# A change to a kernel

A Trainium2 kernel in raw Bass. Each change is traced through the code before it is run; then its result is given, and at the end why.

## The inputs

From the reference program:

~~~python
kernel_name = 'mk_hybrid_d1_jaxref_r8_0af0e0'
~~~

The reference program's inputs, by name, type and shape:

~~~text
L0_attn_a_x: float32 [2, 2048, 128]
L0_attn_a_w_a: float32 [128, 128]
L0_attn_a_w_x: float32 [128, 128]
L0_attn_a_w_out: float32 [128, 64]
L0_attn_a_mat_v_real: float32 [64, 64]
L0_attn_a_mat_v_imag: float32 [64, 64]
L0_attn_a_last_hidden_real: float32 [64]
L0_attn_a_last_hidden_imag: float32 [64]
L0_attn_b_W_qkv: float32 [384, 128]
L0_attn_b_W_out: float32 [128, 128]
L0_ffn_norm_weight: float32 [128]
L0_ffn_router_weight: float32 [16, 128]
L0_ffn_router_bias: float32 [16]
L0_ffn_fc1_weight: float32 [16, 512, 128]
L0_ffn_fc1_bias: float32 [16, 512]
L0_ffn_fc2_weight: float32 [16, 128, 512]
L0_ffn_fc2_bias: float32 [16, 128]
~~~

## The kernel

This version passes the check below. Parts that the changes do not touch are left out, as marked.

~~~python
from contextlib import ExitStack
import concourse.bass as bass
from concourse import mybir
F32 = mybir.dt.float32
BF16 = mybir.dt.bfloat16
F16 = mybir.dt.float16
I32 = mybir.dt.int32
U32 = mybir.dt.uint32
ALU = mybir.AluOpType
ACT = mybir.ActivationFunctionType
AX = mybir.AxisListType
P = 128
# ... lines 13 to 15 left out
        self.engine, self.sem, self.n = engine, sem, 0
# ... lines 17 to 21 left out
    def step(self, instruction):
        self.did(instruction)
        self.settle()
def build(nc, x, wa, wx, wo, vr, vi, vrT, viT, h0r, h0i, wqkvT, woutT, nw, rwT, rb, f1T, f1b, f2T, f2b, out):
    NB, LT, D = x.shape
    INNER = vr.shape[0]
    NTOK = NB * LT
    NT = NTOK // P
    TPG = 4
    NG = NT // TPG
    GW = TPG * P
    NK = LT // GW
# ... lines 34 to 45 left out
    with ExitStack() as ctx:
        def sb(name, shape, dt=F32):
            return ctx.enter_context(nc.sbuf_tensor(name, shape, dt))
        def sem(name):
            return ctx.enter_context(nc.semaphore(name))
        ps = ctx.enter_context(nc.psum_tensor("ps", [P, 8, GW], F32))
        xs = sb("xs", [P, NT, D])
        xT = sb("xT", [P, NTOK])
        tb = sb("tb", [P, NT, TW])
        tbf = tb[:, :, :].rearrange("p a b -> p (a b)")
        ident = sb("ident", [P, P])
        ones = sb("ones", [P, P])
# ... lines 58 to 69 left out
        arena = sb("arena", [P, 18440])
        off = [0]
        def carve(n):
            off[0] += n
            return arena[:, off[0] - n:off[0]]
# ... lines 75 to 83 left out
        sq = carve(4 * GW).rearrange("p (c t) -> p c t", c=4)
# ... lines 85 to 103 left out
        before = sb("before", [P, P], F16)
# ... lines 105 to 118 left out
        L = carve(GW)
        cnt = carve(GW)
        csg = carve(GW)
        even = csg
        exs = carve(GW)
        lesum = carve(2 * NE)
        rinv = carve(NT)
        smx = carve(NT)
        ident16 = carve(P // 2).bitcast(F16)
        gt, eq = (carve(GW // 2).bitcast(F16) for _ in range(2))
        cs16, cd16 = (carve(GW // 2).bitcast(F16) for _ in range(2))
        acc1 = arena[:, off[0]:off[0] + NT * D].rearrange("p (t w) -> p t w", w=D)
        G16 = carve(NE * CAP // 2).bitcast(F16).rearrange("p (e s) -> p e s", e=NE)
        RX = 8
        AHEAD = (RX - 1, RX - 2)
        XE = carve(RX * 2 * TW).rearrange("p (r h w) -> p r h w", r=RX, h=2)
        xeT = carve(2 * CAP).rearrange("p (r s) -> p r s", r=2)
        hT = carve(2 * FT * CAP).rearrange("p (r f s) -> p r f s", r=2, f=FT)
        yv = carve(2 * 2 * D).rearrange("p (r h w) -> p r h w", r=2, h=2)
        b2 = carve(NE * D).rearrange("p (e d) -> p e d", e=NE)
        le16 = carve(FIRST * 32).bitcast(F16)
        exsum = carve(NT * NE // 2).rearrange("p (t e) -> p t e", e=NE // 2)
        rsum = carve(NT)
        assert off[0] <= 18440
        HD = 8
        NH = D // HD
        wqkv = sb("wqkv", [P, 3, P])
# ... lines 146 to 158 stand in the diff
        wb_in = sem("wb_in")
        ND = 7
        NORMED = (0, NG, NG + ND, 2 * NG + ND)
        normed_pool, seg_in_pool = sem("normed_pool"), sem("seg_in_pool")
# ... lines 163 to 175 stand in the diff
        wf_in = [sem(f"wf_in{q}") for q in range(4)]
        router_in, b2_in, fb_in = sem("router_in"), sem("b2_in"), sem("fb_in")
        zeroed, tab_stored, cnt_stored, seg_in = sem("zeroed"), sem("tab_stored"), sem("cnt_stored"), sem("seg_in")
        xe_in = [sem(f"xe_in{r}") for r in range(RX)]
        scattered = [sem(f"scattered{i}") for i in range(2)]
# ... lines 181 to 183 left out
        x_ready_pool, cd_ready, ident16_ready = (sem(n) for n in ("x_ready_pool", "cd_ready", "ident16_ready"))
        base_in, mask_T = sem("base_in"), sem("mask_T")
        sum_ready, rsum_ready, prob_ready = sem("sum_ready"), sem("rsum_ready"), sem("prob_ready")
        HALF_NG = NG // 2
# ... lines 188 to 191 left out
        xe_T, xeT_ready, h_prod, h_ready, y_prod, y_ready, x_ready = (
            sem(n) for n in ("xe_T", "xeT_ready", "h_prod", "h_ready", "y_prod", "y_ready", "x_ready"))
# ... lines 194 to 200 left out
        consts = sem("consts")
        dstep, gstep = sem("dstep"), sem("gstep")
        vp_ready, root_ready = sem("vp_ready"), sem("root_ready")
        normed, transposed, xT_ready = sem("normed"), sem("transposed"), sem("xT_ready")
# ... lines 205 to 221 left out
        over_top = [lev[:, :, sum(LT >> i for i in range(1, TOP)):][:, :, 0:NTOP]]
# ... lines 223 to 227 left out
        def level_done(lv):
            return (NK - 1) * BY_BLOCK + lv
        U_CHUNKS = [(0, GW // 2), (GW // 2, GW // 2)] + [(k * GW, GW) for k in range(1, NK)]
# ... lines 231 to 245 left out
        def _(sp):
            for t, src in ((RT[0:64, 0:64], vrT), (RT[64:128, 64:128], vrT), (RT[0:64, 64:128], viT), (RT[64:128, 0:64], viT)):
                sp.dma_start(t, src).then_inc(inv_in, 16)
            for k in range(NK):
                load_x(sp, NK + k)
            sp.dma_start(waT[:, 0:2, :], wa).then_inc(wab_in, 16)
            sp.dma_start(waT[:, 2:4, :], wx).then_inc(wab_in, 16)
            for b in range(NB):
                sp.dma_start(XC[64 * b:64 * b + 64, 0, 0:1], h0r).then_inc(h0_in, 16)
                sp.dma_start(XC[64 * b:64 * b + 64, 1, 0:1], h0i).then_inc(h0_in, 16)
            for i in range(4):
                sp.dma_start(VV[:, i, :], vr if i < 2 else vi).then_inc(wo_in, 16)
            sp.wait_ge(consts, 2)
            for b in range(NB):
                sp.dma_start(MB[64 * b:64 * b + 64, 2, b, :], wo).then_inc(wo_in, 16)
            sp.dma_start(nwc[:, :], nw).then_inc(fb_in, 16)
            sp.dma_start(b1[:, :, :], f1b).then_inc(fb_in, 16)
            for c in range(NCH):
                sp.dma_start(rbc[c * NE:(c + 1) * NE, :], rb).then_inc(fb_in, 16)
            sp.dma_start(wqkv[:, :, :], wqkvT.rearrange("d (i n) -> d i n", i=3)).then_inc(wb_in, 16)
            sp.dma_start(wou[:, :], woutT).then_inc(wb_in, 16)
            sp.wait_ge(consts, 2)
            for i in range(2):
                sp.dma_start(rwp[:, i, i * NE:(i + 1) * NE], rwT).then_inc(router_in, 16)
            for q in range(4):
                e = slice(4 * q, 4 * q + 4)
                sp.dma_start(f1w[:, e, :], f1T[:, e, :]).then_inc(wf_in[q], 16)
                sp.dma_start(f2w[:, e, :, :], f2T[:, e, :, :]).then_inc(wf_in[q], 16)
            for g in range(NG):
                sp.dma_start(acc[1][g * GW:(g + 1) * GW, :].rearrange("(p r) w -> p (r w)", r=TPG), zero
                             ).then_inc(zeroed, 16)
            def feed(f):
                sp.wait_ge(x1_ready if f == 0 else x3_ready, NG)
                sp.dma_start(b2[:, :, :], f2b.partition_broadcast(P)).then_inc(b2_in, 16)
                for g in range(NG):
                    sp.dma_start((outf if f else acc[0])[g * GW:(g + 1) * GW, :].rearrange("(t p) w -> p t w", p=P),
                                 xs[:, g * TPG:(g + 1) * TPG, :]).then_inc(base_in, 16)
                sp.wait_ge(normed, NORMED[1 + 2 * f] + ND)
                sp.wait_ge(normed_pool, (NG - ND) * (f + 1))
                for q in range(4):
                    sp.dma_start(tab[f][q * 1024:(q + 1) * 1024, 0:D].rearrange("(t p) w -> p t w", p=P), tb[:, 8 * q:8 * q + 8, 0:D]
                                 ).then_inc(tab_stored, 16)
                sp.wait_ge(cnt_ready, f + 1)
                sp.dma_start(cntd[f][:, :], cnt).then_inc(cnt_stored, 16)
                sp.wait_ge(cnt_stored, 16 * (f + 1))
                for c in range(NSP):
                    spread_counts(sp, f, c, seg_in)
                store_gates(sp, f, 0)
                store_gates(sp, f, 1)
                if f:
                    sp.wait_ge(base_in, 16 * NG * 2)
                    sp.wait_ge(out_scattered, 32 * NE)
                    return
                sp.wait_ge(scattered[0], 32 * NE // 2)
                for g in range(NG):
                    sp.dma_start(xs[:, g * TPG:(g + 1) * TPG, :], acc[0][g * GW:(g + 1) * GW, :].rearrange("(t p) w -> p t w", p=P)
                                 ).then_inc(acc_in[g], 16)
                sp.wait_ge(scattered[1], 32 * NE // 2)
                for g in range(NG):
# ... lines 305 to 310 stand in the diff
            G = Count(pool, gstep)
            G.did(pool.memset(ident[:, :], 0.0))
            G.did(pool.memset(ones[:, :], 1.0))
            G.settle()
            pool.affine_select(out=ident[:, :], in_=ident[:, :], compare_op=ALU.not_equal, fill=1.0, base=0,
                               pattern=[[-1, P]], channel_multiplier=1).then_inc(consts, 1)
            pool.memset(zero, 0.0)
            pool.memset(MB, 0.0)
            pool.memset(rwp[:, :, :], 0.0).then_inc(consts, 1)
            pool.wait_ge(consts, 2)
            G.did(pool.memset(same[:, :], 0.0))
            G.did(pool.memset(ione[:, 0:31], 1))
            G.did(pool.memset(ione[:, 31:32], 0))
            G.did(pool.memset(ish[:, 31:32], 0))
            G.did(pool.iota(ish[:, 0:31].bitcast(I32), [[-1, 31]], base=30, channel_multiplier=0))
            G.did(pool.iota(srow[:, :], [[1, CAP]], base=0, channel_multiplier=0, allow_small_or_imprecise_dtypes=True))
            G.step(pool.iota(scol[:, :], [[P, 2]], base=0, channel_multiplier=1, allow_small_or_imprecise_dtypes=True))
            for d in range(-(NCH - 1), NCH):
                G.step(pool.affine_select(out=same[:, :], in_=same[:, :], compare_op=ALU.not_equal, fill=1.0, base=-NE * d,
                                          pattern=[[-1, P]], channel_multiplier=1))
            G.did(pool.tensor_scalar(big[:, :], same[:, :], 2.0 ** 114, None, ALU.mult))
            G.did(pool.tensor_scalar(half_less[:, :], same[:, :], -(2.0 ** 113), None, ALU.mult))
            G.did(pool.memset(cf[:, 1:2], -(CAP - 0.5) / NCH))
            G.did(pool.memset(cf[:, 2:3], -(CAP - 0.5) / NCH + (GW - DCOL) / 2))
            G.did(pool.affine_select(out=before[:, :], in_=same[:, :], compare_op=ALU.is_gt, fill=0.0, base=0,
                                     pattern=[[1, P]], channel_multiplier=-1))
            G.step(pool.tensor_copy(differ[:, :], ident[:, :]))
            pool.affine_select(out=differ[:, :], in_=differ[:, :], compare_op=ALU.not_equal, fill=-1.0, base=-1,
                               pattern=[[-1, P]], channel_multiplier=1).then_inc(consts, 1)
            G.step(pool.memset(sel[:, :, :], 0.0))
            for i in range(2):
                half = sel[:, i, i * NH:(i + 1) * NH]
                G.step(pool.affine_select(out=half, in_=ones[:, 0:NH], compare_op=ALU.is_ge, fill=0.0, base=0,
                                          pattern=[[-HD, NH]], channel_multiplier=1))
                last = pool.affine_select(out=half, in_=half, compare_op=ALU.is_ge, fill=0.0, base=HD - 1,
                                          pattern=[[HD, NH]], channel_multiplier=-1)
            last.then_inc(consts, 1)
            scratch = stage.rearrange("p j d -> p (j d)")
            def level(even, odd, B, n):
                t1 = scratch[:, 0:2 * n].rearrange("p (c t) -> p c t", c=2)
                t2 = scratch[:, 2 * n:4 * n].rearrange("p (c t) -> p c t", c=2)
                G.did(pool.tensor_tensor(t1, odd[:, 0:1, :].to_broadcast([P, 2, n]), even, ALU.mult))
                G.step(pool.tensor_tensor(t2, odd[:, 1:2, :].to_broadcast([P, 2, n]), even, ALU.mult))
                G.did(pool.tensor_tensor(B[:, 0, :], t1[:, 0, :], t2[:, 1, :], ALU.subtract))
                pool.tensor_tensor(B[:, 1, :], t1[:, 1, :], t2[:, 0, :], ALU.add).then_inc(lev_ready, 1)
                G.settle()
            for k in range(NK):
                pool.wait_ge(proj_used, k + 1)
                if k + 1 < NK:
# ... lines 360 to 377 left out
            def feed(f):
                pool.wait_ge(zeroed, 16 * NG)
                pool.wait_ge(normed, NORMED[1 + 2 * f] + 1)
                pool.tensor_copy(ident16, ident[:, :]).then_inc(ident16_ready, 1)
# ... lines 382 to 389 left out
                G.step(pool.tensor_tensor(exsum[:, :, 0:w], ex[:, :, 0:w], ex[:, :, w:2 * w], ALU.add))
                while w > 1:
                    w //= 2
                    last = pool.tensor_tensor(exsum[:, :, 0:w], exsum[:, :, 0:w], exsum[:, :, w:2 * w], ALU.add)
                    if w > 1:
                        G.step(last)
                last.then_inc(sum_ready, 1)
                pool.wait_ge(rsum_ready, f + 1)
                pool.tensor_tensor(ex, ex, rsum.rearrange("p (t e) -> p t e", e=1).to_broadcast([P, NT, NE]), ALU.mult
# ... lines 399 to 403 left out
                def gather(s):
                    e, h = divmod(s, 2)
                    if s == 0:
                        pool.wait_ge(idx_ready, 2 * f + 1)
                    elif s == 2 * FIRST:
# ... lines 409 to 412 left out
                    pool.indirect_dma_start(out=XE[:, e % RX, h, :], out_offset=None, in_=tab[f],
                                            in_offset=bass.IndirectOffsetOnAxis(ap=idx[:, i:i + 1], axis=0)
                                            ).then_inc(xe_in[e % RX], 16)
                def scatter(e):
# ... lines 417 to 420 left out
                    elif e >= 2:
                        pool.wait_ge(scattered[e % 2], 32 * (e // 2))
                    for h in range(2):
                        i = h * NE + e
                        pool.indirect_dma_start(out=outf if f else acc[e % 2],
                                                out_offset=bass.IndirectOffsetOnAxis(ap=idx[:, i:i + 1], axis=0),
                                                in_=yv[:, e % 2, h, :], in_offset=None, compute_op=ALU.add
# ... lines 428 to 445 left out
                for g in range(1, NG, 2):
                    t = slice(g * TPG, (g + 1) * TPG)
                    pool.wait_ge(acc_in[g], 32)
                    pool.tensor_tensor(xs[:, t, :], xs[:, t, :], acc1[:, t, :], ALU.add).then_inc(x_ready_pool, 1)
# ... lines 450 to 470 stand in the diff
            for t, src in ((Rm[0:64, 0:64], vr), (Rm[64:128, 64:128], vr), (Rm[0:64, 64:128], vi), (Rm[64:128, 0:64], vi)):
                act.dma_start(t, src).then_inc(inv_in, 16)
            for k in range(NK):
                load_x(act, k)
            act.wait_ge(consts, 1)
            nc.scalar.activation(s_rt[:, 0:1], ident[:, 0:1], ACT.Sqrt)
# ... lines 477 to 481 left out
            def keep_xT(run, n, g):
                act.wait_ge(transposed, run * NG + n + 1)
                nc.scalar.activation(xT[:, g * GW:(g + 1) * GW], ps[:, 7, :], ACT.Copy).then_inc(xT_ready, 1)
            done = [0]
            def inverse(upto):
                while done[0] < min(upto, len(UNITS)):
                    i, part = UNITS[done[0]]
                    if part == "form":
                        act.wait_ge(nw_Y, i + 1)
                        nc.scalar.activation(Zm[:, :], ps[:, 6, 0:P], ACT.Copy,
                                             scale=PAIRS[i] ** 2 / 4 if i < N_PAIR else 1.0).then_inc(nw_Z, 1)
                    elif part == "square":
                        act.wait_ge(nw_mid, i + 1)
                        nc.scalar.activation(PX[:, :, :], ps[:, 4, 0:2 * P].rearrange("p (a d) -> p a d", a=2), ACT.Copy
                                             ).then_inc(nw_PX, 1)
                    else:
                        act.wait_ge(nw_X, i + 1)
                        nc.scalar.activation(XX[:, 0, :], ps[:, 5, 0:P], ACT.Copy).then_inc(nw_new, 1)
                        act.wait_ge(nw_XT, i + 1)
                        nc.scalar.activation(XX[:, 1, :], ps[:, 4, 0:P], ACT.Copy).then_inc(nw_newT, 1)
# ... lines 502 to 510 left out
            for b in range(NB):
                inverse(AT_FIRST - 1 + b)
                keep_xT(0, b, b * NK)
            for k in range(NK):
# ... lines 515 to 517 left out
                for i, raw in enumerate((av[:, :, k * GW:(k + 1) * GW], XC[:, :, 1 + k * GW:1 + (k + 1) * GW])):
                    act.wait_ge(projected, 2 * k + i + 1)
                    nc.scalar.activation(raw, ps[:, 2 * i:2 * i + 2, :], ACT.Copy).then_inc(raw_ready, 1)
                    inverse(at + 2 * i + 1)
                    if k + 1 < NK:
                        keep_xT(0, 2 * (k + 1) + i, i * NK + k + 1)
# ... lines 524 to 529 left out
            roots(NK - 1)
            inverse(len(UNITS))
            act.wait_ge(nw_newT, N_PAIR + N_LAST + 1)
            lo_, hi_ = slice(0, 64), slice(64, 128)
            for to, frm, scale in ((BD[lo_, 0, lo_], XX[lo_, 1, lo_], 1.0), (BD[hi_, 0, hi_], XX[hi_, 1, hi_], 1.0),
                                   (BD[lo_, 1, lo_], XX[lo_, 1, hi_], 1.0), (BD[hi_, 1, hi_], XX[hi_, 1, lo_], -1.0),
                                   (BD[lo_, 2, lo_], XX[lo_, 1, hi_], -1.0), (BD[hi_, 2, hi_], XX[hi_, 1, lo_], 1.0)):
                last = nc.scalar.activation(to, frm, ACT.Copy, scale=scale)
            last.then_inc(bd_ready, 1)
            act.wait_ge(mt_prod, 1)
            for b, r in enumerate((lo_, hi_)):
                nc.scalar.activation(MB[r, 0, b, :], ps[r, 7, 0:D], ACT.Copy)
                last = nc.scalar.activation(MB[r, 1, b, :], ps[r, 7, D:2 * D], ACT.Copy, scale=-1.0)
            last.then_inc(mt_ready, 1)
            for n in range(2 * NK):
                act.wait_ge(ao_ready, n + 1)
                nc.scalar.activation(xrows[:, :, 2 * n:2 * n + 2, :], ps[:, n, :].rearrange("p (t b d) -> p b t d", t=2, b=NB),
                                     ACT.Copy).then_inc(x1_ready, 1)
            def feed(f):
# ... lines 549 to 551 left out
                for n in range(NG):
                    act.wait_ge(transposed, run * NG + n + 1)
                    nc.scalar.activation(xT[:, n * GW:(n + 1) * GW], ps[:, 6 + n % 2, :], ACT.Copy, scale=nwc[:, 0:1]
                                         ).then_inc(xT_ready, 1)
# ... lines 556 to 570 left out
                nc.scalar.activation(cd16.rearrange("p (e t) -> p e t", e=NE)[:, :, 0:31],
                                     ps[:, 3, :].rearrange("p (e t) -> p e t", e=NE)[:, :, 0:31], ACT.Copy).then_inc(cd_ready, 1)
# ... lines 573 to 588 left out
                    j = n * TPG + t
                    last = nc.scalar.activation(stage[:, (n % 2) * TPG + t, :], xs[:, j, :], ACT.Identity,
                                                scale=s_r[:, j:j + 1], bias=s_d[:, j:j + 1])
                last.then_inc(normed, 1)
            act.wait_ge(shift_ready, 1)
# ... lines 594 to 605 stand in the diff
                    act.wait_ge(ready, n)
                nc.scalar.activation(ex, ps[:, bank, :], ACT.Relu, scale=-1.0).then_inc(neg, 1)
                act.wait_ge(neg, n + 1)
                nc.scalar.activation(ex, ex, ACT.Exp, scale=-1.0).then_inc(exped, 1)
            def spread(n):
# ... lines 611 to 613 left out
                nc.scalar.activation(rd[:, n % 2, :, :, :],
                                     rden.rearrange("p (t a h) -> p t a h", t=TPG, a=1).to_broadcast([P, TPG, HD, NH]), ACT.Copy
                                     ).then_inc(rd_ready, 1)
            def keep_spread(n):
                act.wait_ge(rep_prod, n + 1)
# ... lines 619 to 648 stand in the diff
            feed(1)
        @block.tensor
        def _(pe):
            pe.wait_ge(consts, 1)
            def transposes(run, n, tiles):
# ... lines 654 to 658 left out
                if run * NG + n >= (2 if run else 1):
                    pe.wait_ge(xT_ready, run * NG + n - (1 if run else 0))
                for t in range(TPG):
                    last = nc.tensor.transpose(ps[:, bank, t * P:(t + 1) * P], tiles(t), ident[:, :])
                last.then_inc(transposed, 1)
            pe.wait_ge(nw_sq, 1)
            nc.tensor.matmul(ps[:, 5, 0:1], ones[:, :], nrm[:, 0:1], start=True, stop=True).then_inc(nw_norm, 1)
            pe.wait_ge(nw_start, 1)
            done = [0]
            def inverse(upto):
                while done[0] < min(upto, len(UNITS)):
                    i, part = UNITS[done[0]]
                    pair = i < N_PAIR
                    c = SLOPES.index(PAIRS[i]) if pair else 0
                    if part == "form":
                        nc.tensor.matmul(ps[:, 6, 0:P], ident[:, :], cI[:, c if pair else 9, :], start=True, stop=False)
                        pe.wait_ge(nw_new, i + 1)
                        nc.tensor.matmul(ps[:, 6, 0:P], RT[:, :], XX[:, 0, :], start=False, stop=True).then_inc(nw_Y, 1)
                    elif part == "square":
                        pe.wait_ge(nw_newT, i + 1)
                        nc.tensor.matmul(ps[:, 4, 0:P], ident[:, :], cI[:, 3 + c, :], start=True, stop=False, skip_group_check=True)
                        nc.tensor.matmul(ps[:, 4, P:2 * P], cI[:, 6 + c, :], XX[:, 1, :], start=False, stop=False,
                                         skip_group_check=True)
                        pe.wait_ge(nw_Z, i + 1)
                        nc.tensor.matmul(ps[:, 4, 0:P], Zm[:, :], Zm[:, :], start=False, stop=False, skip_group_check=True)
                        nc.tensor.matmul(ps[:, 4, P:2 * P], Zm[:, :], XX[:, 1, :], start=False, stop=True,
                                         skip_group_check=True).then_inc(nw_mid, 1)
# ... lines 686 to 700 left out
            for k in range(NK):
                at = AT_FIRST + AT_STEP * k
                pe.wait_ge(xT_ready, 2 * k + 2)
# ... lines 704 to 717 left out
            pe.wait_ge(xT_ready, NG)
# ... lines 719 to 737 left out
            pe.wait_ge(raw_ready, 2 * NK)
# ... lines 739 to 754 left out
            def feed(f):
# ... lines 756 to 759 left out
                pe.wait_ge(xT_ready, run * NG + NG)
# ... lines 761 to 815 left out
                def turn(e):
# ... lines 817 to 820 left out
                    for h in range(2):
                        last = nc.tensor.transpose(ps[:, 4 + e % 2, h * P:(h + 1) * P],
                                                   XE[:, e % RX, h, 0:D], ident[:, :])
# ... lines 824 to 850 left out
            def to_xT(m):
                pe.wait_ge(normed, NORMED[2] + m + 1)
                pe.wait_ge(x_ready, HALF_NG)
                pe.wait_ge(x_ready_pool, HALF_NG)
                if m >= 1:
                    pe.wait_ge(k_ready, m)
                for t in range(TPG):
                    last = nc.tensor.transpose(ps[:, 5, t * P:(t + 1) * P], stage[:, (m % 2) * TPG + t, :], ident[:, :])
                last.then_inc(transposed, 1)
            def project_q(m):
                pe.wait_ge(xT_ready, 2 * NG + m + 1)
                if m >= 1:
                    pe.wait_ge(q_ready, m)
                if m >= 2:
                    pe.wait_ge(rden_ready, m - 1)
# ... lines 866 to 881 stand in the diff
                    pe.wait_ge(on_ready, n)
                for j in range(4):
                    last = nc.tensor.matmul(ps[32 * j:32 * j + 32, 4, :], sel[:, i, :], QS[:, 4 * i + j, :],
                                            start=(i == 0), stop=(i == 1), skip_group_check=True)
                last.then_inc(num_prod, 1)
            def denominator(n):
                pe.wait_ge(qz_ready, n + 1)
                if n + 1 < NG:
                    pe.wait_ge(q_ready, n + 2)
                for t in range(TPG):
                    last = nc.tensor.matmul(ps[:, 6, t * NH:(t + 1) * NH], Zc[:, n % 2, t * P:(t + 1) * P], sel[:, 0, 0:NH],
                                            start=True, stop=True)
                last.then_inc(den_prod, 1)
            def spread_reciprocals(n):
                pe.wait_ge(rd_ready, n + 1)
                if n >= 1:
                    pe.wait_ge(x3_ready, n)
                for t in range(TPG):
                    last = nc.tensor.matmul(ps[:, 7, t * P:(t + 1) * P], rd[:, n % 2, t, :, :].rearrange("p e h -> p (e h)"), ident[:, :], start=True, stop=True)
                last.then_inc(rep_prod, 1)
            def project_out(n):
                pe.wait_ge(on_ready, n + 1)
                for t in range(TPG):
                    last = nc.tensor.matmul(ps[:, 7, t * P:(t + 1) * P], On[:, n % 2, t * P:(t + 1) * P], wou[:, :],
                                            start=True, stop=True)
                last.then_inc(fin_prod, 1)
# ... lines 908 to 931 stand in the diff
            V = Count(dve, dstep)
            def tt(o, a, b, op):
                return nc.vector.tensor_tensor(o, a, b, op)
            def ts(o, a, s1, s2, op0, op1=None, **kw):
# ... lines 936 to 938 left out
            def stt(o, a, s, b, op0, op1, **kw):
                return nc.vector.scalar_tensor_tensor(o, a, s, b, op0, op1, **kw)
# ... lines 941 to 943 left out
            def scales(run, mul, eps):
                V.settle()
                V.did(tt(s_d, bst[:, :, 1], bst[:, :, 4], ALU.subtract))
                V.did(tt(s_w, bst[:, :, 2], bst[:, :, 5], ALU.add))
                V.step(tt(s_mean, bst[:, :, 1], bst[:, :, 4], ALU.add))
                V.did(nc.vector.tensor_scalar(s_mean, s_mean, 0.5, None, ALU.mult))
                V.step(tt(s_d, s_d, s_d, ALU.mult))
                V.step(nc.vector.scalar_tensor_tensor(s_w, s_d, P / 4.0, s_w, ALU.mult, ALU.add))
                nc.vector.tensor_scalar(s_vp, s_w, mul / P, eps, ALU.mult, ALU.add).then_inc(vp_ready, 1)
# ... lines 953 to 956 left out
                V.step(nc.vector.tensor_scalar(s_q, s_q, -0.5, 1.5, ALU.mult, ALU.add))
# ... lines 958 to 964 left out
            dve.wait_ge(consts, 1)
            V.did(nc.vector.memset(BD[:, :, :], 0.0))
            for i, a in enumerate(SLOPES):
                for j, value in enumerate((2 / a, a - a * a / 4, a / 2)):
                    V.did(nc.vector.tensor_scalar(cI[:, 3 * j + i, :], ident[:, :], value, None, ALU.mult))
            V.did(nc.vector.tensor_scalar(cI[:, 9, :], ident[:, :], 2.0, None, ALU.mult))
            order = [b * NK + k for k in range(NK) for b in range(NB)]
# ... lines 972 to 993 left out
            def coefficients(k):
# ... lines 995 to 997 left out
                nc.vector.tensor_tensor(mag, sq[:, 0:4:2, :], sq[:, 1:4:2, :], ALU.add).then_inc(mag_ready, 1)
# ... lines 999 to 1007 left out
                tt(A, A, rec.rearrange("p (a t) -> p a t", a=1).to_broadcast([P, 2, GW]), ALU.mult).then_inc(proj_used, 1)
            for k in range(NK):
                norm_a(k)
            dve.wait_ge(consts, 3)
# ... lines 1012 to 1019 left out
            def times(cr, ci, n, q, o, add_to, done=None, count=0):
# ... lines 1021 to 1024 left out
                if add_to:
# ... lines 1026 to 1029 left out
                    else:
                        tt(o, o, t1, ALU.add).then_inc(done, 1)
# ... lines 1032 to 1035 left out
            for c, (t0, w) in enumerate(U_CHUNKS):
# ... lines 1037 to 1043 left out
                tt(v, SS[:, :, e], U[:, :, 1::2], ALU.add).then_inc(u_used, 1)
# ... lines 1045 to 1074 left out
            def feed(f):
# ... lines 1076 to 1081 left out
                ts(L, ps[:, 0, :], rbc[:, 0:1], None, ALU.add).then_inc(logit_ready, 1)
# ... lines 1083 to 1095 left out
                ts(junk, L, 0.0, None, ALU.is_ge, ALU.add, accum_out=cf[:, 0:1]).then_inc(counted, 1)
# ... lines 1097 to 1106 left out
                def bit(r):
                    ts(junk[:, 0:DCOL], even[:, 0:DCOL], cand.bitcast(F32), None, ALU.is_gt, ALU.add, accum_out=cf[:, 0:1]
                       ).then_inc(counted, 1)
                    tt(hit, cand, pb[:, bass.ds(r, 1)], ALU.bitwise_xor).then_inc(both_ready, 1)
                    tt(miss, cand, nb[:, bass.ds(r, 1)], ALU.bitwise_xor).then_inc(both_ready, 1)
# ... lines 1112 to 1120 left out
                ts(junk, L, hit.bitcast(F32), None, ALU.is_ge, ALU.add, accum_out=cf[:, 0:1]).then_inc(counted, 1)
# ... lines 1122 to 1126 left out
                ts(eq, L, T, None, ALU.is_equal, ALU.add, accum_out=cn[:, 2:3]).then_inc(counted, 1)
# ... lines 1128 to 1136 left out
                stt(gt, eq, 0.0, gt, ALU.add, ALU.add, accum_out=cn[:, 3:4]).then_inc(counted, 1)
# ... lines 1138 to 1140 left out
                nc.vector.tensor_tensor_scan(cnt, gt, gt, tk[:, 9:10], ALU.add, ALU.max).then_inc(cnt_ready, 1)
# ... lines 1142 to 1159 left out
                def slots(part, bank, e0, e1):
# ... lines 1161 to 1170 left out
                    V.step(nc.vector.tensor_reduce(le, le3, AX.X, ALU.add))
                    col = ps[:, bank:bank + 2, :].rearrange("p h (e t) -> p h e t", e=NE)[:, :, e0:e1, 31]
                    le = le.rearrange("p (h e) -> p h e", h=2)
                    V.step(stt(le, col, -32.0, le, ALU.mult, ALU.add))
                    ts(idx.rearrange("p (h e) -> p h e", h=2)[:, :, e0:e1], le, 32.0 * P, None, ALU.add).then_inc(idx_ready, 1)
# ... lines 1176 to 1190 left out
                for e in range(NE):
# ... lines 1192 to 1201 left out
                    V.step(tt(y, ps[:, 6 + e % 2, 0:2 * P].rearrange("p (h d) -> p h d", h=2),
                              b2[:, e:e + 1, :].to_broadcast([P, 2, D]), ALU.add))
# ... lines 1204 to 1208 left out
                for g in range(NG):
                    t = slice(g * TPG, (g + 1) * TPG)
                    if g % 2:
                        dve.wait_ge(x_ready_pool, g // 2 + 1)
                    else:
                        dve.wait_ge(acc_in[g], 32)
                        tt(xs[:, t, :], xs[:, t, :], acc1[:, t, :], ALU.add).then_inc(x_ready, 1)
                        dve.wait_ge(x_ready, g // 2 + 1)
                    stats(g)
            feed(0)
# ... lines 1219 to 1257 stand in the diff
                    dve.wait_ge(rd_ready, n)
                V.step(ts(rden, ps[:, 6, 0:TPG * NH], 1e-6 * HD ** 0.5, None, ALU.max))
                nc.vector.reciprocal(rden, rden).then_inc(rden_ready, 1)
            def divide(n):
                dve.wait_ge(num_prod, 2 * (n + 1))
# ... lines 1263 to 1265 left out
                tt(On[:, n % 2, :], ps[:, 4, :], RS, ALU.mult).then_inc(on_ready, 1)
            def add_out(n):
                dve.wait_ge(fin_prod, n + 1)
                row = xs[:, n * TPG:(n + 1) * TPG, :].rearrange("p t d -> p (t d)")
                tt(row, row, ps[:, 7, :], ALU.add).then_inc(x3_ready, 1)
                dve.wait_ge(x3_ready, n + 1)
# ... lines 1272 to 1297 stand in the diff
    import concourse.bacc as bacc
    from concourse.bass_utils import run_bass_kernel_spmd as run
    i = {k[3:]: np.asarray(v) for k, v in inputs.items()}
    inner, dim = i["attn_a_w_out"].shape[1], i["attn_a_w_out"].shape[0]
    E, F, _ = i["ffn_fc1_weight"].shape
# ... lines 1303 to 1326 left out
~~~

## The check

Each version is built for the chip and then run in the instruction-level simulator with its race detector on. The run must end, and the outputs must be finite and agree with the reference within bounds. A version can fail by a data race, a semaphore race, a deadlock, NaN or inf, wrong values, a read of memory that it has not written, or a refusal by the build. The simulator fills memory that was never written with NaN and refuses most reads of bytes that still belong to an earlier tile.

## Change 1, to the kernel above

~~~diff
--- before.py
+++ after.py
@@ -146,13 +146,17 @@
         wou = sb("wou", [P, D])
         sel = sb("sel", [P, 2, 32])
         off[0] = 0
-        qn, kn, Zs, Zc, On = (carve(2 * GW).rearrange("p (r t) -> p r t", r=2) for _ in range(5))
-        KV = carve(2 * GW).rearrange("p (r t) -> p r t", r=2)
-        ST = carve(2 * HD * GW).rearrange("p (r i t) -> p r i t", r=2, i=HD)
+        HW = GW // 2
+        qn, Zc, On = (carve(2 * GW).rearrange("p (r t) -> p r t", r=2) for _ in range(3))
+        ring = carve((HD + 1) * (GW + 1)).rearrange("p (i t) -> p i t", i=HD + 1)
+        vT = carve(2 * GW).rearrange("p (r t) -> p r t", r=2)
+        VR = carve(HD * GW).rearrange("p (i t) -> p i t", i=HD)
+        qk, own, k_even = (carve(2 * HW).rearrange("p (r t) -> p r t", r=2) for _ in range(3))
+        kv_even = carve(6 * HW).rearrange("p (i t) -> p i t", i=6)
         exq, exk = carve(GW), carve(GW)
         rden = carve(TPG * NH)
         rd = carve(2 * GW).rearrange("p (r t e h) -> p r t e h", r=2, t=TPG, h=NH)
-        WV = carve(HD * P).rearrange("p (i h a) -> p i h a", i=HD, h=NH)
+        WV, spread_heads = carve(P), carve(P)
         assert off[0] <= 18440
         RS = tbf[:, HD * GW:(HD + 1) * GW]
         QS = tbf[:, 0:HD * GW].rearrange("p (i t) -> p i t", i=HD)
@@ -163,13 +167,23 @@
         seg_in_act = sem("seg_in_act")
         q_prod, q_neg, q_exp, q_ready = (sem(n) for n in ("q_prod", "q_neg", "q_exp", "q_ready"))
         k_prod, k_neg, k_exp, k_ready = (sem(n) for n in ("k_prod", "k_neg", "k_exp", "k_ready"))
-        v_prod, v_used, state_ready, z_ready = (sem(n) for n in ("v_prod", "v_used", "state_ready", "z_ready"))
-        v_kept, kv_ready = sem("v_kept"), sem("kv_ready")
-        BY_POOL = (2, 4, 6)
-        V_BANKS = 3
-        one = ps[:, 3, 0:1]
-        def pooled(u):
-            return u // HD * len(BY_POOL) + sum(i < u % HD for i in BY_POOL)
+        v_prod, v_kept, state_ready, z_ready = (sem(n) for n in ("v_prod", "v_kept", "state_ready", "z_ready"))
+        vr_in = [sem(f"vr_in{i}") for i in range(HD)]
+        kv_ready, qk_ready, own_sum, own_ready, edge = (sem(n) for n in ("kv_ready", "qk_ready", "own_sum", "own_ready", "edge"))
+        k_even_ready, kv_even_ready = sem("k_even_ready"), sem("kv_even_ready")
+        BY_POOL = (2, 4, 6, 7)
+        def even_slot(i):
+            return 2 + BY_POOL.index(i) if i in BY_POOL else sum(j not in BY_POOL for j in range(i)) % 2
+        kn = ps[:, 3, :]
+        def sums_of(r):
+            return slice(HW * r + 1, HW * r + HW + 1)
+        def last_of(r):
+            return slice(HW * r + HW, HW * r + HW + 1)
+        def sums_for(j, r):
+            a = ring[:, j, HW * r:HW * r + HW + 1]
+            return bass.AP(a.tensor, a.offset, [list(a.ap[0]), [1, HW], [1, 2]])
+        def by_pairs(v):
+            return v.rearrange("p (m t) -> p m t", t=2)
         qz_ready, qs_ready, den_prod, rden_ready = (sem(n) for n in ("qz_ready", "qs_ready", "den_prod", "rden_ready"))
         wv_ready, rd_ready, rs_ready, rep_prod, num_prod, on_ready = (sem(n) for n in ("wv_ready", "rd_ready", "rs_ready", "rep_prod", "num_prod", "on_ready"))
         fin_prod, x3_ready, shift_ready = sem("fin_prod"), sem("x3_ready"), sem("shift_ready")
@@ -305,6 +319,13 @@
                     sp.dma_start(acc1[:, g * TPG:(g + 1) * TPG, :], acc[1][g * GW:(g + 1) * GW, :].rearrange("(t p) w -> p t w", p=P)
                                  ).then_inc(acc_in[g], 16)
             feed(0)
+            for n in range(NG):
+                sp.wait_ge(v_kept, n + 1)
+                for i in range(HD):
+                    if n >= 1:
+                        sp.wait_ge(state_ready, (n - 1) * HD + i + 1)
+                    rows = vT[i * NH:(i + 1) * NH, n % 2, :]
+                    sp.dma_start(VR[:, i, :], rows.rearrange("h (a t) -> h a t", a=1).to_broadcast([NH, HD, GW])).then_inc(vr_in[i], 16)
             feed(1)
         @block.gpsimd
         def _(pool):
@@ -450,21 +471,32 @@
             feed(0)
             for n in range(NG):
                 r = n % 2
+                if n % NK == 0:
+                    pool.memset(ring[:, :, 0:1], 0.0).then_inc(edge, 1)
+                elif r == 0:
+                    pool.wait_ge(state_ready, n * HD)
+                    pool.wait_ge(z_ready, n)
+                    pool.tensor_copy(ring[:, :, 0:1], ring[:, :, GW:GW + 1]).then_inc(edge, 1)
+                pool.wait_ge(edge, n // 2 + 1)
                 pool.wait_ge(z_ready, n + 1)
+                pool.wait_ge(q_ready, n + 1)
                 if n >= 2:
                     pool.wait_ge(den_prod, n - 1)
-                pool.tensor_tensor(Zc[:, r, :], Zs[:, r, :], qn[:, r, :], ALU.mult).then_inc(qz_ready, 1)
+                G.step(pool.tensor_tensor(by_pairs(Zc[:, r, :]), sums_for(HD, r), by_pairs(qn[:, r, :]), ALU.mult))
+                pool.wait_ge(qk_ready, n + 1)
+                pool.tensor_tensor(Zc[:, r, 0::2], Zc[:, r, 0::2], qk[:, r, :], ALU.add).then_inc(qz_ready, 1)
                 for i in range(HD):
                     u = n * HD + i
                     if i + 2 in BY_POOL:
-                        j = pooled(u + 2)
-                        pool.wait_ge(v_kept, j + 1)
-                        pool.wait_ge(k_ready, n + 1)
-                        pool.tensor_tensor(KV[:, j % 2, :], KV[:, j % 2, :], kn[:, r, :], ALU.mult).then_inc(kv_ready, 1)
+                        j = i + 2
+                        pool.wait_ge(vr_in[j], 16 * (n + 1))
+                        pool.wait_ge(k_even_ready, n + 1)
+                        pool.tensor_tensor(kv_even[:, even_slot(j), :], VR[:, j, 0::2], k_even[:, r, :], ALU.mult
+                                           ).then_inc(kv_even_ready, 1)
                     pool.wait_ge(state_ready, u + 1)
                     if n >= 1:
                         pool.wait_ge(num_prod, 2 * (n - 1) + i // 4 + 1)
-                    pool.tensor_tensor(QS[:, i, :], ST[:, r, i, :], qn[:, r, :], ALU.mult).then_inc(qs_ready, 1)
+                    pool.tensor_tensor(by_pairs(QS[:, i, :]), sums_for(i, r), by_pairs(qn[:, r, :]), ALU.mult).then_inc(qs_ready, 1)
             feed(1)
         @block.scalar
         def _(act):
@@ -594,12 +626,10 @@
             norm(0)
             norm(1)
             act.wait_ge(wb_in, 32)
-            for i in range(2):
-                w = wqkv[:, 2, i::2].rearrange("p (h j) -> p j h", h=NH)
-                for j in range(HD // 2):
-                    last = nc.scalar.activation(WV[:, 4 * i + j, :, :], w[:, j, :].rearrange("p (h a) -> p h a", a=1
-                                                                                            ).to_broadcast([P, NH, HD]), ACT.Copy)
-            last.then_inc(wv_ready, 1)
+            act.wait_ge(consts, 4)
+            nc.scalar.activation(WV.rearrange("p (e h) -> p e h", e=HD), wqkv[:, 2, :].rearrange("p (h e) -> p e h", h=NH), ACT.Copy)
+            nc.scalar.activation(spread_heads.rearrange("p (e h) -> p e h", e=HD),
+                                 sel[:, 0:1, 0:NH].to_broadcast([P, HD, NH]), ACT.Copy).then_inc(wv_ready, 1)
             def exp_min(prod, bank, ex, ready, neg, exped, n):
                 act.wait_ge(prod, n + 1)
                 if n >= 1:
@@ -619,30 +649,32 @@
                 if n >= 1:
                     act.wait_ge(on_ready, n)
                 nc.scalar.activation(RS, ps[:, 7, :], ACT.Copy).then_inc(rs_ready, 1)
-            def keep_v(u):
-                j = pooled(u)
-                act.wait_ge(v_prod, u + 1)
-                if j >= 2:
-                    act.wait_ge(state_ready, (j - 2) // len(BY_POOL) * HD + BY_POOL[(j - 2) % len(BY_POOL)] + 1)
-                nc.scalar.activation(KV[:, j % 2, :], ps[:, u % V_BANKS, :], ACT.Copy).then_inc(v_kept, 1)
+            def keep_v(n):
+                act.wait_ge(v_prod, n + 1)
+                if n >= 2:
+                    act.wait_ge(state_ready, (n - 1) * HD)
+                    act.wait_ge(own_ready, n - 1)
+                nc.scalar.activation(vT[:, n % 2, :], ps[:, 2, :], ACT.Copy).then_inc(v_kept, 1)
+            def keep_k_even(n):
+                act.wait_ge(k_ready, n + 1)
+                if n >= 2:
+                    act.wait_ge(kv_even_ready, len(BY_POOL) * (n - 1))
+                    act.wait_ge(z_ready, n - 1)
+                nc.scalar.activation(k_even[:, n % 2, :], kn[:, 0::2], ACT.Copy).then_inc(k_even_ready, 1)
             for n in range(NG + 1):
                 if n < NG:
                     act.wait_ge(transposed, 2 * NG + n + 1)
                     nc.scalar.activation(xT[:, n * GW:(n + 1) * GW], ps[:, 5, :], ACT.Copy).then_inc(xT_ready, 1)
-                if n >= 1:
-                    keep_v((n - 1) * HD + BY_POOL[0])
                 if n < NG:
+                    keep_v(n)
                     exp_min(q_prod, 6, exq, q_ready, q_neg, q_exp, n)
-                if n >= 1:
-                    keep_v((n - 1) * HD + BY_POOL[1])
-                if n < NG:
                     exp_min(k_prod, 5, exk, k_ready, k_neg, k_exp, n)
-                if n >= 1:
-                    keep_v((n - 1) * HD + BY_POOL[2])
                 if n + 2 < NG:
                     norm(n + 2)
                 if n >= 2:
                     keep_spread(n - 2)
+                if n < NG:
+                    keep_k_even(n)
                 if n >= 1:
                     spread(n - 1)
             keep_spread(NG - 1)
@@ -866,16 +898,20 @@
                 nc.tensor.matmul(ps[:, 6, :], wqkv[:, 0, :], xT[:, m * GW:(m + 1) * GW], start=True, stop=True).then_inc(q_prod, 1)
             def project_k(m):
                 nc.tensor.matmul(ps[:, 5, :], wqkv[:, 1, :], xT[:, m * GW:(m + 1) * GW], start=True, stop=True).then_inc(k_prod, 1)
-            def spread_v(n, i):
-                u = n * HD + i
-                if u >= V_BANKS and (u - V_BANKS) % HD in BY_POOL:
-                    pe.wait_ge(v_kept, pooled(u - V_BANKS) + 1)
-                elif u >= V_BANKS:
-                    pe.wait_ge(state_ready, u - V_BANKS + 1)
-                pe.wait_ge(xT_ready, 2 * NG + n + 1)
-                if u == 0:
+            def project_v(m):
+                pe.wait_ge(xT_ready, 2 * NG + m + 1)
+                if m == 0:
                     pe.wait_ge(wv_ready, 1)
-                nc.tensor.matmul(ps[:, u % V_BANKS, :], WV[:, i, :, :].rearrange("p h a -> p (h a)"), xT[:, n * GW:(n + 1) * GW], start=True, stop=True).then_inc(v_prod, 1)
+                else:
+                    pe.wait_ge(own_ready, m)
+                nc.tensor.matmul(ps[:, 2, :], WV, xT[:, m * GW:(m + 1) * GW], start=True, stop=True).then_inc(v_prod, 1)
+            def sum_own(n):
+                pe.wait_ge(qk_ready, n + 1)
+                pe.wait_ge(v_kept, n + 1)
+                nc.tensor.matmul(ps[:, 2, 0:HW], spread_heads, qk[:, n % 2, :], start=True, stop=True).then_inc(own_sum, 1)
+            def numerator_own(n):
+                pe.wait_ge(own_ready, n + 1)
+                nc.tensor.matmul(ps[:, 4, 0::2], ident[:, :], own[:, n % 2, :], start=False, stop=False, skip_group_check=True)
             def numerator(n, i):
                 pe.wait_ge(qs_ready, n * HD + 4 * i + 4)
                 if i == 0 and n >= 1:
@@ -908,24 +944,27 @@
             pe.wait_ge(consts, 4)
             pe.wait_ge(wb_in, 32)
             to_xT(0)
+            project_v(0)
             project_q(0)
             project_k(0)
             for n in range(NG + 2):
-                for i in range(HD):
-                    if n < NG:
-                        spread_v(n, i)
-                    if i == 0 and 1 <= n <= NG:
-                        numerator(n - 1, 0)
-                    if i == 0 and n >= 2:
-                        project_out(n - 2)
-                    if n + 1 < NG and i in (1, 2, 3):
-                        (to_xT, project_q, project_k)[i - 1](n + 1)
-                    if i == 4 and 1 <= n <= NG:
-                        numerator(n - 1, 1)
-                    if i == 4 and 1 <= n <= NG:
-                        spread_reciprocals(n - 1)
-                    if i == 6 and n < NG:
-                        denominator(n)
+                if n < NG:
+                    sum_own(n)
+                if 1 <= n <= NG:
+                    numerator(n - 1, 0)
+                if n >= 2:
+                    project_out(n - 2)
+                if n + 1 < NG:
+                    to_xT(n + 1)
+                    project_v(n + 1)
+                    project_q(n + 1)
+                    project_k(n + 1)
+                if 1 <= n <= NG:
+                    numerator_own(n - 1)
+                    numerator(n - 1, 1)
+                    spread_reciprocals(n - 1)
+                if n < NG:
+                    denominator(n)
             feed(1)
         @block.vector
         def _(dve):
@@ -1219,39 +1258,55 @@
             scales(2, 1.0, EPS)
             V.settle()
             stt(s_d, s_mean, -1.0, s_r, ALU.mult, ALU.mult).then_inc(shift_ready, 1)
-            V.step(nc.vector.memset(one, 1.0))
             def take_q(n):
                 dve.wait_ge(q_exp, n + 1)
                 if n >= 2:
                     dve.wait_ge(qs_ready, HD * (n - 1))
                 stt(qn[:, n % 2, :], ps[:, 6, :], 0.0, exq, ALU.max, ALU.add).then_inc(q_ready, 1)
             def take_k(n):
-                r = n % 2
                 dve.wait_ge(k_exp, n + 1)
-                stt(kn[:, r, :], ps[:, 5, :], 0.0, exk, ALU.max, ALU.add).then_inc(k_ready, 1)
+                stt(kn, ps[:, 5, :], 0.0, exk, ALU.max, ALU.add).then_inc(k_ready, 1)
+            def take_z(n):
                 dve.wait_ge(k_ready, n + 1)
+                dve.wait_ge(k_even_ready, n + 1)
+                if n >= 1:
+                    dve.wait_ge(qz_ready, n)
                 if n % NK:
                     dve.wait_ge(z_ready, n)
-                nc.vector.tensor_tensor_scan(Zs[:, r, :], one.to_broadcast([P, GW]), kn[:, r, :], Zs[:, 1 - r, GW - 1:GW] if n % NK else 0.0,
-                                             ALU.mult, ALU.add).then_inc(z_ready, 1)
+                nc.vector.tensor_tensor_scan(ring[:, HD, sums_of(n % 2)], k_even[:, n % 2, :], kn[:, 1::2],
+                                             ring[:, HD, last_of(1 - n % 2)] if n % NK else 0.0, ALU.add, ALU.add).then_inc(z_ready, 1)
+                if n >= 2:
+                    dve.wait_ge(own_sum, n - 1)
+                    dve.wait_ge(qz_ready, n - 1)
+                dve.wait_ge(q_ready, n + 1)
+                tt(qk[:, n % 2, :], kn[:, 0::2], qn[:, n % 2, 0::2], ALU.mult).then_inc(qk_ready, 1)
             def times_k(u):
-                dve.wait_ge(v_prod, u + 1)
-                tt(ps[:, u % V_BANKS, :], ps[:, u % V_BANKS, :], kn[:, u // HD % 2, :], ALU.mult).then_inc(v_used, 1)
+                n, i = divmod(u, HD)
+                dve.wait_ge(vr_in[i], 16 * (n + 1))
+                if u >= 2:
+                    dve.wait_ge(state_ready, u - 1)
+                if i not in BY_POOL:
+                    tt(kv_even[:, even_slot(i), :], kn[:, 0::2], VR[:, i, 0::2], ALU.mult).then_inc(kv_ready, 1)
+                tt(ps[:, 0, u % 2 * HW:(u % 2 + 1) * HW], kn[:, 1::2], VR[:, i, 1::2], ALU.mult).then_inc(kv_ready, 1)
+            def products(u):
+                n, i = divmod(u, HD)
+                return n * (2 * HD - len(BY_POOL)) + sum(1 if j in BY_POOL else 2 for j in range(i + 1))
             def running_sum(u):
                 n, i = divmod(u, HD)
-                r = n % 2
+                dve.wait_ge(kv_ready, products(u))
                 if i in BY_POOL:
-                    dve.wait_ge(kv_ready, pooled(u) + 1)
-                    ones_in, kv = one, KV[:, pooled(u) % 2, :]
-                else:
-                    dve.wait_ge(v_used, u + 1 - pooled(u + 1))
-                    ones_in, kv = ones[:, 0:1], ps[:, u % V_BANKS, :]
-                if n >= 2:
-                    dve.wait_ge(qs_ready, u - 2 * HD + 1)
+                    dve.wait_ge(kv_even_ready, n * len(BY_POOL) + BY_POOL.index(i) + 1)
+                if n >= 1:
+                    dve.wait_ge(qs_ready, u - HD + 1)
                 if n % NK:
                     dve.wait_ge(state_ready, u - HD + 1)
-                nc.vector.tensor_tensor_scan(ST[:, r, i, :], ones_in.to_broadcast([P, GW]), kv, ST[:, 1 - r, i, GW - 1:GW] if n % NK else 0.0,
-                                             ALU.mult, ALU.add).then_inc(state_ready, 1)
+                nc.vector.tensor_tensor_scan(ring[:, i, sums_of(n % 2)], kv_even[:, even_slot(i), :], ps[:, 0, u % 2 * HW:(u % 2 + 1) * HW],
+                                             ring[:, i, last_of(1 - n % 2)] if n % NK else 0.0, ALU.add, ALU.add).then_inc(state_ready, 1)
+            def times_v(n):
+                dve.wait_ge(own_sum, n + 1)
+                if n >= 2:
+                    dve.wait_ge(num_prod, 2 * (n - 1))
+                tt(own[:, n % 2, :], ps[:, 2, 0:HW], vT[:, n % 2, 0::2], ALU.mult).then_inc(own_ready, 1)
             def take_den(n):
                 dve.wait_ge(den_prod, n + 1)
                 if n >= 1:
@@ -1272,26 +1327,30 @@
                 stats(n)
             take_q(0)
             take_k(0)
+            take_z(0)
             times_k(0)
             for n in range(NG + 2):
                 for i in range(HD):
                     u = n * HD + i
-                    if i == HD - 1 and n + 1 < NG:
-                        dve.wait_ge(k_ready, n + 2)
-                    if u + 1 < NG * HD and (u + 1) % HD not in BY_POOL:
+                    if n < NG and i + 1 < HD:
                         times_k(u + 1)
+                    if i == HD - 2 and n + 1 < NG:
+                        take_k(n + 1)
                     if n < NG:
                         running_sum(u)
-                    if i == 1 and n >= 2:
+                    if i == 1 and n < NG:
+                        times_v(n)
+                    if i == 2 and n >= 2:
                         add_out(n - 2)
                     if i == 3 and n + 1 < NG:
                         take_q(n + 1)
-                    if i == 4 and n + 1 < NG:
-                        take_k(n + 1)
                     if i == 5 and 1 <= n <= NG:
                         divide(n - 1)
                     if i == 7 and n < NG:
                         take_den(n)
+                if n + 1 < NG:
+                    take_z(n + 1)
+                    times_k((n + 1) * HD)
             feed(1)
 def kernel(**inputs):
     import numpy as np
~~~

### Trace

1. Hunks, in order.
 - Arena: `Zs`, `KV`, `ST` and two-slot `kn` go. `ring`, `vT`, `VR`, `qk`, `own`, `k_even`, `kv_even`, `spread_heads` come. `WV` shrinks to P columns.
 - Semaphores: `vr_in[0..7]`, `qk_ready`, `own_sum`, `own_ready`, `edge`, `k_even_ready`, `kv_even_ready` are new. `kn` becomes PSUM bank 3. Helpers are added.
 - SP: eight broadcasts per group, `vT` to `VR`.
 - Pool: fills column 0 of `ring`, `Zc` in two steps, even products, `QS` from overlapping pairs.
 - ACT: `WV` reordered, `spread_heads`, `keep_v` once per group, `keep_k_even`.
 - PE: `project_v`, `sum_own` on bank 2, `numerator_own` on bank 4, new order.
 - DVE: half-length scans, `take_z`, `times_v`, new order.

2. Sizes and space. `tab` is stored as 4 times 1024 rows from 8 tiles each, so NT=32, NG=8, GW=512, HW=256. With P=128, NH=16, HD=8. Words: 3072 + 4617 = 7689; `vT` 8713; `VR` 12809; three of 512 give 14345; `kv_even` 15881; exponents 16905; `rden` 16969; `rd` 17993; two P give 18249. That is under 18440.

3. Is the paired recurrence right? `tensor_tensor_scan(ring[...], kv_even, odd products, ..., ALU.add, ALU.add)` gives S[m] = S[m-1] + even[m] + odd[m]. `sums_for` reads columns 256r+m and 256r+m+1, so an odd token sees the full sum and an even token lacks its own term. For Z that term is supplied by `Zc[:, r, 0::2] + qk`. For the state, `spread_heads` sums `qk` over a head and `times_v` multiplies by `vT`. The time arithmetic closes.

4. Ring edges. For group 2, Pool waits `state_ready` 16 and `z_ready` 2, then copies column 512 to column 0. The group 3 scan rewrites 257..512 only after `qs_ready` of group 2 (`u - HD + 1`), or `qz_ready` 3 for the Z row, both after that copy. Group 4 starts again from `memset` and initial value 0.0. Column 256, read by group 1, is protected by the same waits when group 2 rewrites it.

5. Buffer reuse. DVE even slots for i=0,1,3,5 are 0,1,0,1. `times_k(3)` waits `state_ready` 2, so scan 0 is done; `times_k(5)` waits 4; u=8 waits 7. Bank 0 halves alternate with u, and scan u-2 is done by `state_ready` u-1. Pool slots 2..5 are reused after Pool has waited for every state of the previous group. `products(u)` adds 12 per group, matching four indices with one increment and four with two.

6. Operands and banks. Each new DVE product or scan takes one PSUM input: bank 3 with `k_even`, `qn` or `VR`; bank 0 with `kv_even`; bank 2 with `vT`. The Trainium skill's PSUM page allows VectorE at most one PSUM tensor input, so this is legal. Pool touches SBUF only. In the attention loop bank 3 is read by ACT only in `keep_k_even`, and DVE waits `k_even_ready` before its next touch. Bank 2 goes PE, ACT (`v_kept`), PE (`own_sum`), DVE (`own_ready`), PE, each link waited on.

7. Can it hang? Group 0: `project_v(0)`, `keep_v(0)`, the `VR` loads, q and k, `take_k`, `keep_k_even`, `take_z`, `sum_own`, `times_v(0)` at i=1, then `project_v(1)` on `own_ready` 1. `take_q(1)` at i=3 satisfies `denominator(0)`'s `q_ready` 2, and `take_den(0)` follows at i=7. In the middle, ACT's n=2 runs `keep_spread(0)`, which needs `rep_prod` 1 from PE's n=1. PE reaches it after `own_ready` 2, from `times_v(1)` at i=1. `divide(0)` at i=5 then gets `rs_ready`. At n=8 and 9 only finishing work remains. No cycle appears.

8. Broadcast rows. `WV` column e*16+h holds weight column 8h+e, so `vT` partition is e*16+h. `rows = vT[i * NH:(i + 1) * NH, ...]` with `to_broadcast([NH, HD, GW])` puts v component e=i of head h on partitions 8h..8h+7, matching k. Partitions lie in dim 0 of the source and the zero step in a later dim, which the DMA page's partition rule permits. Whether the builder accepts [16, 8, 512] against [128, 512] cannot be settled from the printed lines.

9. Where does each component land after the numerator? The unchanged lines are `matmul(ps[32 * j:32 * j + 32, 4, :], sel[:, i, :], QS[:, 4 * i + j, :]`, and `sel` half i fills columns i*16..i*16+15. So `QS` index 4i+j lands on rows 32j + 16i + h, which is block 2j+i. The removed code took `wqkv[:, 2, i::2]` with `p (h j) -> p j h` and stored column 8h+2j+i at index 4i+j. Index and block therefore agreed: component 2j+i in block 2j+i.

10. The new code at the same place: `VR[:, i, :]` is component i, `ring[:, i]` its state, `QS[:, i, :]` its product, with no permutation. Index 0 goes to block 0, 1 to 2, 2 to 4, 3 to 6, 4 to 1, 5 to 3, 6 to 5, 7 to 7. Six of eight blocks hold another component.

11. Could something downstream use the new order? `numerator_own` multiplies by `ident`, adding component e to block e, so even tokens even mix two orders. `RS` is the same for every e and corrects nothing. `wou` is still loaded from `woutT` and used unchanged by `project_out`, which needed block e to hold component e. No hunk touches `sel`, `numerator` or `wou`. The mismatch stands, independent of any host ordering of columns, since it is relative to the removed code.

12. Aliasing at entry. The group 0 `memset(ring[:, :, 0:1], 0.0)` follows Pool's `feed(0)` with no wait on DVE. Its columns are words 3072 to 7176. The arena offsets of `L`, `acc1` and their neighbours depend on left-out lines, so an overlap with a late reader cannot be shown. `VR` loads follow `v_kept`, which comes after `to_xT(0)` has waited on `x_ready` and `x_ready_pool`.

13. Weighing. The permuted components arise on every schedule, are finite, and feed the residual through `wou` for every token but the first of each sequence. A race at the first `memset` and a shape refusal of the broadcast are possible but not shown. The forecast is a run that ends with wrong values.

Verdict before the run: it gives wrong values (chance of passing: 6 in 100).

### Result

The version failed with a data race.

~~~text
RaceCondition: Single-core race (core 0)
WRITE(arena) without proper synchronization with prior op READ(arena) which is DVE instruction #586, but this WRITE is only synchronized with DVE instructions through #585.
Prior Instruction I-4937 : DVE TensorTensor wait:S[acc_in0]>=32 out=[dt.float32@xs_set:[[4096, 128], [1, 512]]] in=[dt.float32@xs_set:[[4096, 128], [1, 512]], dt.float32@arena_set+3232:[[18440, 128], [1, 512]]] op=AluOpType.add  update:S[x_ready]++1
Current Instruction I-787 :  PL Memset out=[dt.float32@arena_set+3072:[[18440, 128], [513, 9]]] mode=Const constant=0  update:S[edge]++1
~~~

## Trying a fix

Step 12 suspected this memset: Pool's I-787 writes column 0 of `ring` without waiting for DVE #586, I-4937, which reads `acc1`. A wait for `x_ready` at `HALF_NG` orders them. Steps 9 to 11 also hold, so `VR` slot `i` must take component `2 * (i % 4) + i // 4`.

~~~diff
--- before.py
+++ after.py
@@ -325,5 +325,6 @@
                     if n >= 1:
                         sp.wait_ge(state_ready, (n - 1) * HD + i + 1)
-                    rows = vT[i * NH:(i + 1) * NH, n % 2, :]
+                    c = 2 * (i % 4) + i // 4
+                    rows = vT[c * NH:(c + 1) * NH, n % 2, :]
                     sp.dma_start(VR[:, i, :], rows.rearrange("h (a t) -> h a t", a=1).to_broadcast([NH, HD, GW])).then_inc(vr_in[i], 16)
             feed(1)
@@ -473,4 +474,5 @@
                 r = n % 2
                 if n % NK == 0:
+                    pool.wait_ge(x_ready, HALF_NG)
                     pool.memset(ring[:, :, 0:1], 0.0).then_inc(edge, 1)
                 elif r == 0:
~~~

DVE increments `x_ready` on each of its four `acc1` additions, so the wait puts all of them before the memset, and DVE needs nothing from Pool's attention loop first. The permuted `VR` load puts component 2j+i at index 4i+j, the block `numerator` and `numerator_own` share. No buffer or count changes. The remaining risk is a later race that this stop hid, or an overlap resting on left-out lines; a pass is more likely. Chance of passing: 77 in 100.

The patched version failed with a data race.

~~~text
RaceCondition: Single-core race (core 0)
WRITE(arena) without proper synchronization with prior op READ(arena) which is Pool instruction #189, but this WRITE is only synchronized with Pool instructions through #188.
Prior Instruction I-786 :  PL TensorTensor wait:S[acc_in7]>=32 out=[dt.float32@xs_set+3584:[[4096, 128], [1, 512]]] in=[dt.float32@xs_set+3584:[[4096, 128], [1, 512]], dt.float32@arena_set+6816:[[18440, 128], [1, 512]]] op=AluOpType.add  update:S[x_ready_pool]++1
Current Instruction I-788 :  PL Memset wait:S[x_ready]>=4 out=[dt.float32@arena_set+3072:[[18440, 128], [513, 9]]] mode=Const constant=0  update:S[edge]++1
~~~

### A second try, on top of the first

The first fault is gone; its patch fell short. I-788 now waits for `x_ready` 4, but the message names another reader: Pool #189, I-786, the addition for group 7, which reads `arena` from word 6816 to 7327. Column 0 of `ring` is 3072 + 513k, and k = 8 gives 7176, inside it. Program order on Pool does not count as a wait: only #188 is covered. A wait for `x_ready_pool` at `HALF_NG`, as in `to_xT`, supplies the missing order without moving a buffer. DVE has the same slip: at i = 6 `times_k(u + 1)` reads `kn`, then `take_k(n + 1)` overwrites it. The wait on `state_ready` does not cover that product. `kv_ready` at `products(n * HD - 1)`, or 12n, does.

~~~diff
--- before.py
+++ after.py
@@ -475,4 +475,5 @@
                 if n % NK == 0:
                     pool.wait_ge(x_ready, HALF_NG)
+                    pool.wait_ge(x_ready_pool, HALF_NG)
                     pool.memset(ring[:, :, 0:1], 0.0).then_inc(edge, 1)
                 elif r == 0:
@@ -1268,4 +1269,6 @@
             def take_k(n):
                 dve.wait_ge(k_exp, n + 1)
+                if n >= 1:
+                    dve.wait_ge(kv_ready, products(n * HD - 1))
                 stt(kn, ps[:, 5, :], 0.0, exk, ALU.max, ALU.add).then_inc(k_ready, 1)
             def take_z(n):
~~~

Pool's four odd-group additions raise `x_ready_pool` to 4 before the memset, so its own reads are ordered too. All 12n increments of `kv_ready` are issued before `take_k(n)`, so DVE cannot block on a later one. Neither wait changes data or space. Other reuses on one engine, such as the halves of bank 0 and the ring columns, are already behind waits. A further hidden race or wrong value remains possible, but a pass is more likely. Chance of passing: 77 in 100.

The patched version passed the check.

The run confirms that the patched version ends race-free with values within bounds; it was not run on a chip. The patch cures the reported races and keeps the paired scans. It gives up any start of Pool's first memset before the residual additions end, and of `take_k` before the previous group's last product ends. The `kv_ready` wait and the permuted `VR` load were not tested alone, so neither is proven necessary to the check.

## Why change 1 failed

The rule comes from the messages: an engine's write must be ordered, by a wait or an explicit drain, after an earlier read of the same bytes. The second run shows that this check asks it of a reader on the writer's own engine too.

In the kernel before the change, Pool's first instruction after `feed(0)` waited for `z_ready`. That count came from a DVE scan queued after DVE's additions and after its waits for `x_ready_pool`, so it ordered both sets of reads. The change put the memset ahead of that wait.

A chip is exposed to the DVE pair: the Trainium skill's architecture page says that engines run independently and synchronize only through semaphores, so a zero could replace an `acc1` value before DVE adds it. No chip run is shown. Pool's own pair is another matter: both instructions start at partition 0, so each Q7 core works on the same partitions in both and begins its share of the memset only after its share of the addition. There the wait for `x_ready_pool` answers the check; no fault on a chip is shown for that pair, or for the pair on DVE that the `kv_ready` wait orders.

The trace in hindsight. Step 12 went wrong. It quoted the memset, noted "no wait on DVE", then dropped the suspicion because offsets "depend on left-out lines". The carves printed from `L` up to `acc1` add up: 2048 + 32 + 32 + 32 + 64 + 512 + 512 = 3232, the message's offset. The reset before `L` is not printed, but with that base `acc1` covers 3232 to 7327, and so eight of the memset's nine words. The step also left out Pool's own additions. Its remark about the `VR` loads is true, but the waits in `to_xT(0)` hold PE and the loads behind it, not Pool's memset.

Step 13 therefore ranked the race below wrong values. The permutation of steps 9 and 10 holds by the printed lines, and the patched version, which maps the components back, agrees with the reference. What the permutation alone would have done was not run, since the race stopped the check first.

To carry over. When a re-laid-out arena gains a new first write, list the last readers and writers of the old buffers at those words on every engine, the writer's own included, and find the wait or explicit drain on the writer's own queue that orders each. A wait held by another engine does not protect it, unless the writer waits for something that follows it.
